# Expert feed-forward of layer 0: the hidden-remainder subtraction for ten early blocks moved from VectorE to GpSimd, and the schedule that splits expert weights into high and low halves made earlier

A Trainium2 kernel in raw Bass, reviewed for correctness before it was run.

## The reference

~~~python
import numpy as np
import jax
import jax.numpy as jnp
def _softmax(x, axis=-1):
    return jax.nn.softmax(x, axis=axis)
def _gelu(x):
    return jax.nn.gelu(x, approximate=True)
def _silu(x):
    return jax.nn.silu(x)
def _sigmoid(x):
    return jax.nn.sigmoid(x)
def _layernorm(x, axis=-1, eps=1e-05):
    m = jnp.mean(x, axis=axis, keepdims=True)
    v = jnp.var(x, axis=axis, keepdims=True)
    return (x - m) / jnp.sqrt(v + eps)
def _scatter_add(tgt, idx, src, axis=0):
    return tgt.at[idx].add(src)
def _segment_sum(src, seg, n):
    return jax.ops.segment_sum(src, seg, n)
kernel_name = 'mk_xattn_ffn_d2_seqx_r4_5a370c'
def setup_inputs(seed: int=0):
    np.random.seed(seed)
    _w = jnp.asarray
    def _rec_inputs():
        import jax
        import jax.numpy as jnp
        _rk = jax.random.key(seed)
        x = -0.0003929 + 0.9999 * jax.random.normal(jax.random.fold_in(_rk, 1), (32, 128, 256), jnp.float32)
        _lenS = 128 - jax.random.randint(jax.random.fold_in(_rk, 7), (32,), 0, max(1, 128 // 4) + 1, jnp.int32)
        _lenS2 = 128 - jax.random.randint(jax.random.fold_in(_rk, 8), (32,), 0, max(1, 128 // 4) + 1, jnp.int32)
        _ctx_1024P = jax.random.normal(jax.random.fold_in(_rk, 11), (32, 16, 256), jnp.float32)
        _ctx_1024c = jax.random.dirichlet(jax.random.fold_in(_rk, 511), 0.3 * jnp.ones((16,), jnp.float32), (32, 128))
        _ctx_1024t = jnp.einsum('bsk,bkd->bsd', _ctx_1024c, _ctx_1024P)
        _ctx_1024t = _ctx_1024t * jax.lax.rsqrt(jnp.mean(jnp.square(_ctx_1024t)) + 1e-12) * 0.953939
        ctx_1024 = 2.81802e-05 + 1.00001 * (_ctx_1024t + 0.3 * jax.random.normal(jax.random.fold_in(_rk, 611), (32, 128, 256), jnp.float32))
        _validS = jnp.arange(128)[None, :] < _lenS[:, None]
        _validS2 = jnp.arange(128)[None, :] < _lenS2[:, None]
        _causal = jnp.tril(jnp.ones((128, 128), dtype=bool))
        mask_BxS_bk1 = jnp.broadcast_to(_validS[:, :], (32, 128))
        return (x, ctx_1024, mask_BxS_bk1)
    x, ctx_1024, mask_BxS_bk1 = _rec_inputs()
    def _L0_xattn_setup():
        import jax, jax.numpy as jnp
        import numpy as np
        B, L, D = (4, 1024, 256)
        key = jax.random.key(seed)
        k1, k2 = jax.random.split(key)
        Q = jax.random.normal(k1, (B, L, D), dtype=jnp.float32)
        K = jax.random.normal(k2, (B, L, D), dtype=jnp.float32)
        return {'Q': Q, 'K': K}
    _L0_xattn_all = _L0_xattn_setup()
    _L0_xattn_in = {k: v for k, v in _L0_xattn_all.items() if k in ()}
    del _L0_xattn_all
    def _L0_ffn_setup():
        import jax, jax.numpy as jnp
        import numpy as np
        TOP_K = 2
        key = jax.random.key(seed)
        k1, k2, k3, k4 = jax.random.split(key, 4)
        B, T, D, H, E = (2, 512, 256, 512, 8)
        x = jax.random.normal(k1, (B, T, D), dtype=jnp.float32)
        w12 = jax.random.normal(k2, (E, 2 * H, D), dtype=jnp.float32) * D ** (-0.5)
        w3 = jax.random.normal(k3, (E, D, H), dtype=jnp.float32) * H ** (-0.5)
        gate_w = jax.random.normal(k4, (E, D), dtype=jnp.float32) * D ** (-0.5)
        return {'x': x, 'w12': w12, 'w3': w3, 'gate_w': gate_w}
    _L0_ffn_all = _L0_ffn_setup()
    _L0_ffn_in = {k: v for k, v in _L0_ffn_all.items() if k in ('w12', 'w3', 'gate_w')}
    del _L0_ffn_all
    def _L1_xattn_setup():
        import jax, jax.numpy as jnp
        import numpy as np
        B, S, D = (16, 512, 256)
        NEG_BIG = 1000000000.0
        key0 = jax.random.key(seed)
        kq, kk, kv, km = jax.random.split(key0, 4)
        query = jax.random.normal(kq, (B, S, D), dtype=jnp.float32)
        key = jax.random.normal(kk, (B, S, D), dtype=jnp.float32)
        value = jax.random.normal(kv, (B, S, D), dtype=jnp.float32)
        mask = jax.random.randint(km, (B, S), 0, 2).astype(jnp.bool_)
        return {'query': query, 'key': key, 'value': value, 'mask': mask}
    _L1_xattn_all = _L1_xattn_setup()
    _L1_xattn_in = {k: v for k, v in _L1_xattn_all.items() if k in ()}
    del _L1_xattn_all
    def _L1_ffn_setup():
        import jax, jax.numpy as jnp
        import numpy as np
        EPS = 1e-05
        def rmsnorm(x):
            var = jnp.mean(jnp.square(x), axis=-1, keepdims=True)
            return x * jax.lax.rsqrt(var + 1e-06)
        def activation_quant(x):
            scale = 127.0 / jnp.clip(jnp.max(jnp.abs(x), axis=-1, keepdims=True), EPS, None)
            return jnp.clip(jnp.round(x * scale), -128, 127) / scale
        def weight_quant(w):
            scale = 1.0 / jnp.clip(jnp.mean(jnp.abs(w)), EPS, None)
            return jnp.clip(jnp.round(w * scale), -1, 1) / scale
        def bitlinear(x, w, b):
            xn = rmsnorm(x)
            xq = xn + jax.lax.stop_gradient(activation_quant(xn) - xn)
            wq = w + jax.lax.stop_gradient(weight_quant(w) - w)
            return jnp.einsum('bsi,oi->bso', xq, wq) + b
        key = jax.random.key(seed)
        k1, k2, k3 = jax.random.split(key, 3)
        B, S, D, H = (4, 512, 256, 1024)
        x = jax.random.normal(k1, (B, S, D), dtype=jnp.float32)
        w1 = jax.random.normal(k2, (H, D), dtype=jnp.float32) * D ** (-0.5)
        b1 = jnp.zeros((H,), dtype=jnp.float32)
        w2 = jax.random.normal(k3, (D, H), dtype=jnp.float32) * H ** (-0.5)
        b2 = jnp.zeros((D,), dtype=jnp.float32)
        return {'x': x, 'w1': w1, 'b1': b1, 'w2': w2, 'b2': b2}
    _L1_ffn_all = _L1_ffn_setup()
    _L1_ffn_in = {k: v for k, v in _L1_ffn_all.items() if k in ('w1', 'b1', 'w2', 'b2')}
    del _L1_ffn_all
    return {'x': x, 'ctx_1024': ctx_1024, 'mask_BxS_bk1': mask_BxS_bk1, 'L0_ffn_w12': _L0_ffn_in['w12'], 'L0_ffn_w3': _L0_ffn_in['w3'], 'L0_ffn_gate_w': _L0_ffn_in['gate_w'], 'L1_ffn_w1': _L1_ffn_in['w1'], 'L1_ffn_b1': _L1_ffn_in['b1'], 'L1_ffn_w2': _L1_ffn_in['w2'], 'L1_ffn_b2': _L1_ffn_in['b2']}
def reference(x, ctx_1024, mask_BxS_bk1, L0_ffn_w12, L0_ffn_w3, L0_ffn_gate_w, L1_ffn_w1, L1_ffn_b1, L1_ffn_w2, L1_ffn_b2):
    import jax
    import jax.numpy as jnp
    def _L0_xattn_ref(Q, K):
        import jax, jax.numpy as jnp
        import numpy as np
        B, L, D = (4, 1024, 256)
        scores = jnp.einsum('btd,bsd->bts', K, K)
        Lq = Q.shape[1]
        mask = jnp.tril(jnp.ones((Lq, Lq), dtype=scores.dtype))
        scores = scores * mask[None, :, :]
        Q_proj = jnp.einsum('bts,bsd->btd', scores, Q)
        return Q + Q_proj
    def _L0_ffn_ref(x, w12, w3, gate_w):
        import jax, jax.numpy as jnp
        import numpy as np
        TOP_K = 2
        E = gate_w.shape[0]
        H = w3.shape[-1]
        scores = jnp.einsum('btd,ed->bte', x, gate_w)
        topk_scores, topk_idx = jax.lax.top_k(scores, TOP_K)
        topk_probs = jax.nn.softmax(topk_scores, axis=-1)
        total_probs = jnp.sum(jax.nn.one_hot(topk_idx, E, dtype=topk_probs.dtype) * topk_probs[..., None], axis=-2)
        h12 = jnp.einsum('btd,ehd->bteh', x, w12)
        h1, h2 = (h12[..., :H], h12[..., H:])
        hidden = jax.nn.silu(h1) * h2
        expert_out = jnp.einsum('bteh,edh->bted', hidden, w3)
        y = jnp.sum(total_probs[..., None] * expert_out, axis=-2)
        return y
    def _L1_xattn_ref(query, key, value, mask):
        import jax, jax.numpy as jnp
        import numpy as np
        B, S, D = (16, 512, 256)
        NEG_BIG = 1000000000.0
        d = query.shape[-1]
        scale = 1.0 / jnp.sqrt(jnp.asarray(d, dtype=query.dtype))
        e = jnp.einsum('bid,bjd->bij', query, key) * scale
        m = mask.astype(query.dtype)[:, :, None]
        e = e - (1.0 - m) * NEG_BIG
        a = jax.nn.softmax(e, axis=-1)
        return jnp.einsum('bij,bjd->bid', a, value)
    def _L1_ffn_ref(x, w1, b1, w2, b2):
        import jax, jax.numpy as jnp
        import numpy as np
        EPS = 1e-05
        def rmsnorm(x):
            var = jnp.mean(jnp.square(x), axis=-1, keepdims=True)
            return x * jax.lax.rsqrt(var + 1e-06)
        def activation_quant(x):
            scale = 127.0 / jnp.clip(jnp.max(jnp.abs(x), axis=-1, keepdims=True), EPS, None)
            return jnp.clip(jnp.round(x * scale), -128, 127) / scale
        def weight_quant(w):
            scale = 1.0 / jnp.clip(jnp.mean(jnp.abs(w)), EPS, None)
            return jnp.clip(jnp.round(w * scale), -1, 1) / scale
        def bitlinear(x, w, b):
            xn = rmsnorm(x)
            xq = xn + jax.lax.stop_gradient(activation_quant(xn) - xn)
            wq = w + jax.lax.stop_gradient(weight_quant(w) - w)
            return jnp.einsum('bsi,oi->bso', xq, wq) + b
        h = bitlinear(x, w1, b1)
        h = jax.nn.gelu(h, approximate=False)
        return bitlinear(h, w2, b2)
    x = x + _L0_xattn_ref(_layernorm(x, axis=-1), ctx_1024)
    x = x + _L0_ffn_ref(_layernorm(x, axis=-1), L0_ffn_w12, L0_ffn_w3, L0_ffn_gate_w)
    x = x + _L1_xattn_ref(_layernorm(x, axis=-1), ctx_1024, ctx_1024, mask_BxS_bk1)
    x = x + _L1_ffn_ref(_layernorm(x, axis=-1), L1_ffn_w1, L1_ffn_b1, L1_ffn_w2, L1_ffn_b2)
    return x
_drawn_inputs = setup_inputs
def setup_inputs(seed=0):
    import zlib
    import numpy as np
    out = dict(_drawn_inputs(seed))
    spreads = {'L1_ffn_b1': (0.0, 2.0), 'L1_ffn_b2': (0.0, 2.0)}
    factors = {'L0_ffn_w12': 8.0,
     'L0_ffn_w3': 8.0,
     'L0_ffn_gate_w': 8.0,
     'L1_ffn_w1': 64.0,
     'L1_ffn_w2': 64.0}
    for name, (base, spread) in spreads.items():
        noise = np.random.default_rng([zlib.crc32(name.encode()), seed]).standard_normal(out[name].shape)
        drawn = base * np.exp(spread * noise) if base else spread * noise
        out[name] = jnp.asarray(drawn.astype(out[name].dtype))
    for name, factor in factors.items():
        out[name] = (out[name] * factor).astype(out[name].dtype)
    return out
~~~

## The kernel before

This version passed the check below.

Parts that the change does not touch are left out, as marked.

~~~python
from contextlib import ExitStack
from functools import partial
from itertools import islice
import concourse.bass as bass
from concourse import mybir
ALU = mybir.AluOpType
ACT = mybir.ActivationFunctionType
DT = mybir.dt
F32, F32R, F16, BF16 = DT.float32, DT.float32r, DT.float16, DT.bfloat16
I32, U32, U8 = DT.int32, DT.uint32, DT.uint8
AX_X = mybir.AxisListType.X
P = 128
T = 32
D = 256
DC = D // P
E = 8
H = 512
HC = H // P
F = 1024
FC = F // P
Q = 4
NQ = T // Q
R = 2 * Q
NR = T // R
NB = 2 * T + E - 1
REGION = T * P + P
SPARE = E * REGION
Z_ROWS = SPARE + (E - 1) * P
ZP = 14
HANDED = 8
ZW = 2 * D + 8
PAD = NB * P
TOKENS = PAD + 2 * T * P
SOON = 20
NB1 = 32
EARLY = 16
KEPT = 48
ROWS_AT, SUMS_AT, NORMS_AT = (56, 58, 63, 67), 54, 64
WEIGH = 8
ZB = 4
READ = 8
LN_EPS = 1e-5
RMS_EPS = 1e-6
QUANT_EPS = 1e-5
NEG_BIG = 1e9
Z_SCALE = 1024.0
ROUND = 1.5 * 2.0 ** 23
LOW_MID = 0x4600
ROUND_LOW = ROUND + LOW_MID
LOW_STEP = 256.0
LOW_OFFSET = 6.0
RSQRT_SEED = 0x5F3759DF
HUGE = 3e38
def after(eng, sem, count):
    if not (isinstance(count, int) and count <= 0):
        eng.wait_ge(sem, count)
def apart(eng, sem, count):
    if isinstance(count, int):
        after(eng, sem, count)
    else:
        eng.wait_ge(sem, count)
        eng.nop(nofuse=True)
class Chain:
    def __init__(self, eng, sem, start):
        self.eng, self.sem, self.start, self.n = eng, sem, start, 0
    def post(self, ins):
        ins.then_inc(self.sem, 1)
        self.n += 1
    def join(self):
        self.eng.wait_ge(self.sem, self.start + self.n)
    def link(self, ins):
        self.post(ins)
# ... lines 73 to 106 left out
VARIANCE_N = 8
RSQRT_N = 11
# ... lines 109 to 113 left out
def build(nc, x, turned, c_rows, c_turned, mask, w12, w3, gate, w1, b1, w2, b2, out):
    z_rows = nc.dram_tensor("z_rows", (Z_ROWS, ZW // 2), I32, kind="Internal").ap()
    token_rows = nc.dram_tensor("rows_of_tokens", (TOKENS, D), F32, kind="Internal").ap()
    b1_rows = nc.dram_tensor("b1_part_rows", (2, F), F32, kind="Internal").ap()
    whole = ExitStack()
    with whole:
        def sbw(name, shape, dt):
            return whole.enter_context(nc.sbuf_tensor(name, shape, dt))
        def sem(name):
            return whole.enter_context(nc.semaphore(name))
        PS = whole.enter_context(nc.psum_tensor("banks", [P, 8, 512], F32))
# ... lines 125 to 131 left out
        def sbm(name, shape, dt):
            return moe.enter_context(nc.sbuf_tensor(name, shape, dt))
# ... lines 134 to 144 left out
        with nc.Block() as block:
# ... lines 146 to 162 left out
            def _(dve):
                first_layer[4](dve)
                second_layer[4](dve)
def raw_of(W, at):
    flat = W.rearrange("p s a c h -> p s (a c h)").bitcast(F32)
    return flat[:, at, :].rearrange("p s n -> p (s n)")
def part_of(W, at, part):
    return W[:, at, part, :, :].rearrange("p s c h -> p (s c h)")
def layer0(nc, beside, sem, sbm, PS, X1, ident, ident16, rowmask, zp, W12, W3, blk_slot, blk_row,
           blk_scale, z_rows, token_rows, xd, turned, gate, mask, w12, w3):
# ... lines 173 to 184 left out
    rows = []
    def block_values(eng, table, j, most):
        _, found = nc.values_load_multi_w_load_instructions(
            table[0:1, j:min(j + READ, NB)], engines=(eng,), min_val=0, max_val=most,
            skip_runtime_bounds_check_because="sums of counts that are at most the number of rows or experts")
        return found
    st = ExitStack()
    with st:
        def sb(name, shape, dt=F32):
            return st.enter_context(nc.sbuf_tensor(name, shape, dt))
# ... lines 195 to 197 left out
        g = sb("hidden_T", [P, H])
        gh = sb("hidden_T_high", [P, 2, H], F16)
        gl = sb("hidden_T_low", [P, 2, H], F16)
        cT = win[:, :, :, :, :].rearrange("p u a c h -> p (u a c h)").bitcast(F32).rearrange("p (t d) -> p t d", t=2 * Q)
        junk = zturn[:, :, :, :].rearrange("p z c t -> p (z c t)").bitcast(BF16).rearrange("p (n d) -> p n d", n=2)
# ... lines 203 to 228 left out
        order = sb("slots_by_rank", [P, 2 * E], I32)
        late_work = work[:, 2 * D + 2 * E:2 * D + 2 * E + 4 * (T - SOON) * E].rearrange("p (k t e) -> p k t e", k=4, e=E)
        y = work[:, 0:Q * (D + E)].rearrange("p (u d) -> p u d", u=Q)
        z = work[:, Q * (D + E):Q * (D + E) + 2 * D].rearrange("p (u d) -> p u d", u=2)
# ... lines 233 to 242 left out
        LG = sb("logits", [P, T, E])
# ... lines 244 to 253 left out
        w_in = [sem(f"w_of_expert_in{e}") for e in range(E)]
        gm_in = sem("gate_and_mask_in")
        ones_made, made, set_up = sem("ones_made"), sem("constants_made"), sem("set_up")
        x_stat, y_made, norms_made = sem("x_stat"), sem("y_made"), sem("norms_made")
        sc_made, sm_made, qp_made, x1_made, x1_stat = (sem(n) for n in (
            "scores_made", "scores_masked", "qproj_made", "x1_made", "x1_stat"))
        z_made, zh_made, zl_made, lg_made = (sem(n) for n in (
            "z_made", "z_high_made", "z_low_made", "logits_made"))
        g_summed, xg_made, xg_kept, yg_made, gap_made = (sem(n) for n in (
            "gate_summed", "x_by_gate_made", "x_by_gate_kept", "y_by_gate_made", "gaps_scaled"))
        picked, ranked, put, tables = sem("picked"), sem("ranked"), sem("places_put"), sem("block_tables")
        spread_made = sem("block_values_spread")
        scattered = [sem(f"z_scattered{k}") for k in range(ZP)]
        tails = sem("tails_zeroed")
        exped, told_put = sem("gap_exped"), sem("told_put")
        squared, totalled, scaled = sem("moe_w_squared"), sem("moe_w_totalled"), sem("moe_w_scaled")
        w_high, w_low = sem("w12_and_w3_high"), sem("w_low")
        z_in = [sem(f"z_turned{n}") for n in range(ZB)]
        h1_made, h2_made, s_made, g_made = (sem("moe_" + n) for n in ("h1", "h2", "silu", "hidden"))
        win_made = sem("moe_w12_of_block")
        gh_made, gl_made, yo_made, ye_made = (sem("moe_" + n) for n in ("hidden_high", "hidden_low", "y", "ye"))
        told_got, weighed = sem("told_got"), sem("rows_weighed")
        handed = [sem(f"rows_handed{k}") for k in range(HANDED)]
        all_handed = sem("all_rows_handed")
        SCALE = 13
        FIRST_LINKS, SECOND_LINKS = 17, 19
        SET_UP = 9
        NORM, LATE_NORM = 17, VARIANCE_N + RSQRT_N + 3
        PICK, PUT = 13, 7
        MADE = 18
        ORDERED, SPREAD1, TABLE1 = 16, 25, 29
        SPREAD2, TABLE2 = TABLE1 + 28, TABLE1 + 32
        TAILS = 16 * (E + 2)
        batches = ((0, 4, None, None), (4, 8, None, None), (8, 14, 0, 4), (14, 20, 4, 8), (20, 26, 8, 14),
                   (26, 32, 14, 20), (32, 32, 20, 32))
        batch_step = {1: 1, 2: 6, 3: 10, 4: 16, 5: 22}
        spans, col_x, col_z, batch_x, batch_z = [], {}, {}, {}, {}
        n = 0
        for b, (x0, x1, z0, z1) in enumerate(batches):
            lo = n
            for t in range(x0, x1):
                col_x[t], batch_x[t], n = n, b, n + 1
            for t in range(z0 or 0, z1 or 0):
                col_z[t], batch_z[t], n = n, b, n + 1
            spans.append((lo, n))
        x_stat_step = {0: (4, 8), 2: (8, 9), 3: (9, 11), 4: (11, 12), 5: (12, 14), 6: (14, 16), 7: (16, 17), 8: (17, 18),
                       9: (18, 20), 10: (20, 21), 11: (21, 22), 12: (22, 23), 13: (23, 24), 14: (24, 26)}
        x_stat_step.update({t - 11: (t, t + 1) for t in range(26, T)})
        z_step = {t: t + 7 if t < 8 else t + 9 for t in range(SOON)}
        z_tiles = {s0: [t for t in z_step if z_step[t] == s0] for s0 in range(T + 1)}
        late_z = {t - 10: t for t in range(SOON, T)}
        ROUTES = ((0, 4), (4, 8), (8, 14), (14, 20), (20, 32))
        route_end = [t1 for t0, t1 in ROUTES]
        LAST = len(ROUTES) - 1
        SOON_ROUTES = route_end.index(SOON) + 1
        pieces = []
        for t0, t1 in ROUTES:
            cuts = [t0] + [t for t in range(t0 + 1, t1) if t % ZP == 0] + [t1]
            pieces.append(list(zip(cuts[:-1], cuts[1:])))
        pieces_done = [sum(len(p) for p in pieces[:r + 1]) for r in range(len(ROUTES))]
        route_of = {t: r for r, (t0, t1) in enumerate(ROUTES) for t in range(t0, t1)}
        SPARE_BANK = 5
        UP_BANKS = (1, 2, 3, 4, 0)
        rank_bank = [7] * LAST + [SPARE_BANK]
        w12_step = {0: 0, 3: 1, 5: 2, 8: 3, 10: 4, 12: 5, 14: 6, 16: 7}
        w3_step = {2: 0, 4: 1, 7: 2, 9: 3, 11: 4, 13: 5, 15: 6, 17: 7}
        x_step = {1: 4, 4: 5, 7: 6, 10: 7}
        w12_square = {5: 0, 8: 1, 11: 2, 14: 3, 16: 4, 18: 5, 21: 6, 23: 7}
        w3_square = {6: 0, 9: 1, 12: 2, 15: 3, 17: 4, 19: 5, 22: 6, 24: 7}
        TOTAL_STEP = 25
        TABLE_STEP = 27
        LOWS = ((0, 0, 768), (0, 768, 1536), (0, 1536, 2048), (1, 0, 256), (1, 256, 1024))
        NLOW = len(LOWS)
        HIGHS = ((0, 0, 1024), (0, 1024, 2048), (1, 0, 1024))
        high_step = {28: (0, 0), 29: (0, 1), 31: (1, 0)}
        low_step = {29: ((0, 0),), 30: ((0, 1), (0, 2))}
        high_at = {4 * k - 7 + n: (k, n) for k in range(2, E) for n in range(3)}
        low_at = {0: ((1, 2),), 1: ((1, 3), (1, 4))}
        for k in range(2, E):
            low_at.update({4 * k - 6: ((k, 0),), 4 * k - 5: ((k, 1),), 4 * k - 4: ((k, 2), (k, 3)), 4 * k - 3: ((k, 4),)})
        RANK_AT, EXP_AT, PUT_AT, TABLE_AT, SPREAD_AT = 8, 9, 10, 13, 22
        MOVED = [32 * len(range(k, T, ZP)) for k in range(ZP)]
        def moved(j):
            return 16 * (j // HANDED) + 16
        def kept_at(j):
            return j % T if j < KEPT else EARLY + j % (T - EARLY)
        def kept_before(j):
            return j - T if j < KEPT + T - EARLY else j - (T - EARLY)
        def up_bank(j, half):
            return PS[:, UP_BANKS[(2 * j + half) % len(UP_BANKS)], :]
        def z_of(t):
            return z[:, t % 2, :] if t < SOON else late_z3[:, t % 3, :]
        def normed(b):
            return NORM * (b + 1) if b < len(batches) - 1 else NORM * b + LATE_NORM
        def x_row(t):
            return X1[:, t, :]
        def raw(kind, at):
            return raw_of((W12, W3)[kind], at)
        def part(kind, at, which):
            return part_of((W12, W3)[kind], at, which)
        def slots_by_rank(eng):
            _, found = nc.values_load_multi_w_load_instructions(
                order[0:1, :], engines=(eng,), min_val=0, max_val=E,
                skip_runtime_bounds_check_because="numbers of experts, or of the slot beside theirs")
            return [bass.ds(n, 1) for n in found[E:]], [bass.ds(n, 1) for n in found[0:E]]
        def sync(sp):
# ... lines 360 to 402 left out
            for k in range(ZP):
                sp.wait_ge(scattered[k], 32 * len(range(k, SOON, ZP)))
            for j in range(ZB):
                load(j)
# ... lines 407 to 411 left out
            for j in range(ZB, NB):
# ... lines 413 to 417 left out
                if j == NB1 - 2 * ZB:
                    sp.wait_ge(tables, TABLE1 + 1)
                    _, tail = nc.values_load_multi_w_load_instructions(
                        tail_row[0:1, :], engines=(mybir.EngineType.SP,), min_val=0, max_val=SPARE - P,
                        skip_runtime_bounds_check_because="a region's first row and its count of rows, at most the number of rows")
                    for e in range(E):
                        sp.dma_start(z_rows[bass.ds(tail[e], P), :], zeros).then_inc(tails, 16)
# ... lines 425 to 435 left out
                if j % READ == 0:
                    after(sp, weighed, WEIGH * (j // READ))
                    for n in range(j, min(j + READ, NB)):
                        load_told(n)
        def gpsimd(pool):
# ... lines 441 to 478 left out
            def hand_out(j):
                pool.wait_ge(weighed, WEIGH * (j // READ + 1))
                pool.wait_ge(ye_made, j + 1)
                after(pool, handed[j % HANDED], moved(j - HANDED) if j >= HANDED else 0)
                pool.indirect_dma_start(token_rows[:, :], bass.IndirectOffsetOnAxis(ap=dest[:, j:j + 1], axis=0),
                                        X1[:, kept_at(j), :], None, compute_op=ALU.add).then_inc(handed[j % HANDED], 16)
            def late_norms():
                b = len(batches) - 1
                lo, hi = spans[b]
                pool.wait_ge(norms_made, NORM * b)
                pool.wait_ge(x1_stat, batches[b][3])
                ch = Chain(pool, norms_made, NORM * b)
                m, gap, vr, r, u = (a[:, lo:hi] for a in (msum, mdif, var, rst, tmp))
                for _ in variance(pool, ch, stt[:, lo:hi, :], m, gap, vr, 1.0, LN_EPS):
                    pass
                for _ in rsqrt_small(pool, ch, r, vr, u, gap):
                    pass
                ch.post(pool.tensor_scalar(m, m, -1.0, None, ALU.mult))
                ch.link(pool.tensor_tensor(nsc[:, lo:hi], r, unit[:, lo:hi], ALU.mult))
                ch.post(pool.tensor_tensor(nbi[:, lo:hi], m, nsc[:, lo:hi], ALU.mult))
                assert ch.n == LATE_NORM, ch.n
            def low_late_z(t):
                pool.wait_ge(zl_made, t)
                pool.wait_ge(zh_made, t + 1)
                pool.tensor_tensor(zp[:, t % ZP, D // 2:D].bitcast(F16), z_of(t), zp[:, t % ZP, 0:D // 2].bitcast(F16), ALU.subtract)\
                    .then_inc(zl_made, 1)
            for t in range(SOON):
                scatter(t)
            late_norms()
            low_late_z(SOON)
            for t in range(SOON, T):
                if t + 1 < T:
                    low_late_z(t + 1)
                scatter(t)
            for k in range(ZP):
                pool.wait_ge(scattered[k], MOVED[k])
            pool.sem_inc(tails, 16)
            for g0 in range(NQ):
                pool.wait_ge(rows_in[g0], 32)
            pool.wait_ge(zeroed, 16 * NQ)
            for j in range(NB):
                hand_out(j)
                if j == NORMS_AT:
                    beside["norms"](pool)
            for j in range(NB - HANDED, NB):
                pool.wait_ge(handed[j % HANDED], moved(j))
            pool.sem_inc(all_handed, 1)
        def scalar(act):
            a = nc.scalar
            def square(e, n, count):
                after(act, squared, count - 1)
                act.wait_ge(w_in[e], 32)
                at = slice(e, e + 1)
                a.activation(junk[:, count % 2, :], raw(0, at)[:, n * 2 * H:(n + 1) * 2 * H] if n < 2 else raw(1, at), ACT.Square, accum_out=ss[:, 3 * e + n:3 * e + n + 1]).then_inc(squared, 1)
            def high_w(k, kind):
                after(act, w_low, NLOW * k - (3, 0)[kind] if k else 0)
                a.activation(part(kind, to[k], 0), raw(kind, own_slot[k]), ACT.Copy,
                             scale=by_rank[:, 7 + kind, k:k + 1]).then_inc(w_high, 1)
# ... lines 537 to 547 left out
            def make_z(t):
                after(act, zl_made, t - 1 if t < SOON else t - 2)
                act.wait_ge(norms_made, normed(batch_z[t]))
                c = col_z[t]
# ... lines 552 to 566 left out
            def round_g(j, u):
                after(act, yo_made, j - 1)
                act.wait_ge(g_made, j + 1)
                a.activation(gh[:, u, :], g[:, :], ACT.Copy).then_inc(gh_made, 1)
            def keep_y(j, u):
                if j < T:
                    act.wait_ge(rows_in[j // Q], 32)
                else:
                    n = kept_before(j)
                    act.wait_ge(handed[n % HANDED], moved(n))
                act.wait_ge(weighed, WEIGH * (j // READ + 1))
                act.wait_ge(yo_made, j + 1)
                a.activation(X1[:, kept_at(j), :], PS[:, 6 + u, 0:D], ACT.Copy, scale=weight[:, j:j + 1]).then_inc(ye_made, 1)
            count = 0
# ... lines 581 to 605 left out
            for j in range(NB):
# ... lines 607 to 619 left out
                if j == 0:
                    high_w(1, 1)
                if j in high_at:
                    high_part(*high_at[j])
            beside["q"](act)
            keep_y(NB - 1, (NB - 1) % 2)
        def tensor(pe):
# ... lines 627 to 668 left out
            def spread_out(again):
                n = NB - NB1 if again else NB1
                pe.wait_ge(tables, SPREAD2 if again else SPREAD1)
                pe.matmul(PS[:, SPARE_BANK if again else 6, 0:6 * n], ones[0:n, :], spread_of(again)[0:n, :, :].rearrange("p c j -> p (c j)"),
                          start=True, stop=True).then_inc(spread_made, 1)
            def may_go_up(j):
                if j < NB:
                    pe.wait_ge(win_made, j + 1)
                    after(pe, s_made, j - 1)
                    after(pe, g_made, j - 2)
                    pe.wait_ge(z_in[j % ZB], 16 * (j // ZB) + 16)
            def up(j, u):
                for half, done in ((0, h1_made), (1, h2_made)):
                    if j == 0 and half == 1:
                        pe.wait_ge(x1_made, T - 1)
                        pe.wait_ge(lg_made, T - 1)
                    for hc in range(HC):
                        at = half * H + hc * P
                        n = 0
                        for c in range(DC):
                            for zpart, wp in ((0, 0), (1, 0), (0, 1)):
                                k = zpart * DC + c
                                mm = pe.matmul(up_bank(j, half)[:, hc * P:(hc + 1) * P],
                                               win[:, u, wp, c, at:at + P], zturn[:, j % ZB, k, :],
                                               start=(n == 0), stop=(n == 3 * DC - 1))
                                n += 1
                    mm.then_inc(done, 1)
            def down(j, u, e):
                pe.wait_ge(gl_made, j + 1)
                after(pe, ye_made, j - 1)
                n = 0
                for c in range(HC):
                    for gg, wp in ((gh, 1), (gh, 0), (gl, 0)):
                        mm = pe.matmul(PS[:, 6 + u, 0:D], gg[:, u, c * P:(c + 1) * P],
                                       W3[:, e, wp, c, :].rearrange("p a d -> p (a d)"),
                                       start=(n == 0), stop=(n == 3 * HC - 1))
                        n += 1
                        if n == 3 * HC - 2:
                            may_go_up(j + 3)
                mm.then_inc(yo_made, 1)
            pe.wait_ge(made, MADE)
            pe.wait_ge(gm_in, 32)
            for c in range(DC):
                mm = pe.matmul(PS[:, 7, 0:E], ones[:, :], gT[:, c, :], start=(c == 0), stop=(c == DC - 1))
            mm.then_inc(g_summed, 1)
            pe.wait_ge(set_up, SET_UP)
            for s0 in range(T + 1):
                if s0 - 3 in route_end:
                    rank(route_end.index(s0 - 3))
                if s0 < T:
# ... lines 719 to 752 left out
        def spread_of(again):
            n = NB - NB1 if again else NB1
            home = work[:, 2 * E * T:] if again else s[:, E * T:]
            return home[:, 0:6 * n].rearrange("p (c j) -> p c j", c=6)
        def vector(dve):
# ... lines 758 to 792 left out
            def norms(b):
# ... lines 794 to 802 left out
                ch.post(v.tensor_tensor(m, s_in[:, :, 1], s_in[:, :, 4], ALU.add))
                ch.post(v.tensor_tensor(gap, s_in[:, :, 1], s_in[:, :, 4], ALU.subtract))
                ch.post(v.tensor_tensor(vr, s_in[:, :, 2], s_in[:, :, 5], ALU.add))
                yield
# ... lines 807 to 884 left out
            def low_w(k, n):
# ... lines 886 to 888 left out
                else:
                    dve.wait_ge(w_high, 4 + 3 * (k - 2) + (1 if n == 0 else 2 + kind))
                after(dve, w_low, NLOW * k - (3, 2, 2, 0, 0)[n] if k else 0)
                v.scalar_tensor_tensor(out=part(kind, to[k], 1)[:, c0:c1], in0=raw(kind, own_slot[k])[:, c0:c1],
                                       scalar=by_rank[:, 7 + kind, k:k + 1], in1=part(kind, to[k], 0)[:, c0:c1],
                                       op0=ALU.mult, op1=ALU.subtract).then_inc(w_low, 1)
            def route_work(r):
                if r == LAST:
# ... lines 897 to 966 left out
            def tell_tails():
                dve.wait_ge(put, PUT * len(ROUTES))
                v.tensor_copy(tail_row[:, :], next_row[:, len(ROUTES) % 2, :]).then_inc(tables, 1)
            def block_tables():
                n = NB1
# ... lines 972 to 1024 left out
                ch.join()
                ch.post(v.tensor_tensor(lead[:, 0:E], blocks, bend, ALU.subtract))
                ch.post(v.tensor_tensor(hot[:, 0:E], own_j[:, 0:1].broadcast_to([P, E]), bend, ALU.is_ge))
                ch.post(v.tensor_scalar(lead[:, E:E + 1], bend[:, E - 1:E], -1.0, None, ALU.mult))
# ... lines 1029 to 1032 left out
                ch.join()
                ch.post(v.tensor_scalar(taken, lead[:, 0:E], float(NB1), 0.0, ALU.add, ALU.max))
                ch.post(v.tensor_reduce(found, hot[:, 0:E], AX_X, ALU.add))
                yield
# ... lines 1037 to 1039 left out
                ch.post(v.tensor_tensor(hot, exp_e[:, 0:E + 1], found.broadcast_to([P, E + 1]), ALU.is_equal))
                ch.post(v.tensor_tensor(taken, taken, blocks, ALU.min))
                yield
                ch.join()
# ... lines 1044 to 1066 left out
            def late_tables():
                n = NB - NB1
                K = 2 * E
# ... lines 1070 to 1082 left out
                ch = Chain(dve, tables, TABLE1 + 1)
                dve.wait_ge(put, PUT * len(ROUTES))
                ch.post(v.tensor_tensor(counts, next_row[:, :, :], exp_base[:, 0:E].unsqueeze(1).broadcast_to([P, 2, E]),
                                        ALU.subtract))
                yield
                for k in range(2):
# ... lines 1089 to 1103 left out
                ch.join()
                ch.post(v.tensor_tensor(halves(length), ends_of[:, 1:3, :], ends_of[:, 0:2, :], ALU.subtract))
                yield
                ch.join()
# ... lines 1108 to 1110 left out
                ch.post(v.tensor_tensor(hot[:, 0:K], own_j[:, 0:1].broadcast_to([P, K]), bend, ALU.is_ge))
                ch.post(v.tensor_tensor(lead[:, 0:K], length, bend, ALU.subtract))
                ch.post(v.tensor_scalar(lead[:, K:K + 1], bend[:, K - 1:K], -1.0, None, ALU.mult))
                ch.post(v.tensor_scalar(by_rank[:, 0, :], by_rank[:, 2, :], float(REGION), None, ALU.mult))
# ... lines 1115 to 1136 left out
                ch.post(v.scalar_tensor_tensor(out=own[:, 0:1], in0=led, scalar=float(P), in1=own[:, 0:1],
                                               op0=ALU.mult, op1=ALU.add))
                yield
                ch.join()
                ch.post(v.tensor_tensor(spread[0:n, :, :], ident[0:n, 0:n].unsqueeze(1).broadcast_to([n, 6, n]),
                                        own[0:n, :].unsqueeze(2).broadcast_to([n, 6, n]), ALU.mult))
                assert TABLE1 + 1 + ch.n == SPREAD2, ch.n
                yield
                dve.wait_ge(spread_made, 2)
                keep_tables(ch, PS[:, SPARE_BANK, 0:6 * n], slice(NB1, NB))
                assert TABLE1 + 1 + ch.n == TABLE2, ch.n
            def hold(j, u):
                if j % READ == 0 and j:
                    if j == NB1:
                        dve.wait_ge(tables, TABLE2)
                    e[:] = block_values(mybir.EngineType.DVE, blk_slot, j, E)
                dve.wait_ge(w_low, NLOW * min(E, (j - 1) // 4 + 1) if j >= 2 else 3)
                after(dve, h2_made, j - 1)
                v.tensor_copy(win[:, u, :, :, :].rearrange("p a c h -> p (a c h)"),
                              W12[:, bass.ds(e[j % READ], 1), :, :, :].rearrange("p b a c h -> p (b a c h)")).then_inc(win_made, 1)
            def hidden(j, u):
                after(dve, gl_made, j)
                dve.wait_ge(s_made, j + 1)
                dve.wait_ge(h2_made, j + 1)
                v.scalar_tensor_tensor(out=g[:, :], in0=up_bank(j, 1), scalar=blk_scale[:, 1, j:j + 1],
                                       in1=s[:, :], op0=ALU.mult, op1=ALU.mult).then_inc(g_made, 1)
            def rest_g(j, u):
                after(dve, yo_made, j - 1)
                dve.wait_ge(gh_made, j + 1)
                if j == 0:
                    dve.wait_ge(w_low, NLOW)
                v.tensor_tensor(gl[:, u, :], g[:, :], gh[:, u, :], ALU.subtract).then_inc(gl_made, 1)
            def weigh(b):
                cols = slice(READ * b, min(READ * b + READ, NB))
                n = cols.stop - cols.start
                ch = Chain(dve, weighed, WEIGH * b)
                dve.wait_ge(told_got, 16 * cols.stop)
                ch.post(v.tensor_tensor(hit[:, 0:n], told_in[:, cols, 1], blk_code[:, cols], ALU.is_equal))
                ch.link(v.tensor_scalar(share[:, 0:n], told_in[:, cols, 2], 1.0, None, ALU.add))
                ch.post(v.scalar_tensor_tensor(out=aim[:, 0:n], in0=hit[:, 0:n], scalar=-float(T * P),
                                               in1=told_in[:, cols, 0], op0=ALU.mult, op1=ALU.add))
                ch.post(v.reciprocal(share[:, 0:n], share[:, 0:n]))
                ch.link(v.tensor_tensor(hit[:, 0:n], hit[:, 0:n], told_in[:, cols, 2], ALU.max))
                ch.post(v.tensor_tensor(dest[:, cols], aim[:, 0:n], spill[:, cols], ALU.max))
                ch.link(v.tensor_tensor(share[:, 0:n], share[:, 0:n], blk_scale[:, 2, cols], ALU.mult))
                ch.link(v.tensor_tensor(weight[:, cols], hit[:, 0:n], share[:, 0:n], ALU.mult))
# ... lines 1183 to 1185 left out
            for b, (x0, x1, z0, z1) in enumerate(batches):
                if z1:
                    v.memset(unit[:, col_z[z0]:col_z[z1 - 1] + 1], (0.375 if z1 < T else 1.0) * Z_SCALE).then_inc(set_up, 1)
            dve.wait_ge(gm_in, 32)
            dve.wait_ge(g_summed, 1)
            v.tensor_scalar(gmean[:, :], PS[:, 7, 0:E], 1.0 / (D * Z_SCALE), None, ALU.mult).then_inc(set_up, 1)
            dve.wait_ge(set_up, SET_UP - 2)
            v.scalar_tensor_tensor(out=gT[:, :, :], in0=gT[:, :, :], scalar=1.0 / Z_SCALE,
                                   in1=gmean[:, :].unsqueeze(1).broadcast_to([P, DC, E]), op0=ALU.mult,
                                   op1=ALU.subtract).then_inc(set_up, 1)
            v.tensor_scalar(rowmask[:, :], mf[:, :], -NEG_BIG, NEG_BIG, ALU.mult, ALU.add).then_inc(set_up, 1)
            dve.wait_ge(set_up, SET_UP)
# ... lines 1198 to 1208 left out
            for s0 in range(T + 1):
                b = [b for b in batch_step if batch_step[b] == s0]
                norm_links = norms(b[0]) if b else iter(())
                if s0 - 1 in route_end:
                    choice_links = choose(route_end.index(s0 - 1))
# ... lines 1214 to 1243 left out
                if 2 <= s0:
                    x1_moments(s0 - 2)
                if s0 == min(low_step):
                    dve.wait_ge(tables, ORDERED)
                    own_slot, to = slots_by_rank(mybir.EngineType.DVE)
# ... lines 1249 to 1274 left out
            hold(2, 0)
            rest_g(0, 0)
            for j in range(NB):
                u = j % 2
# ... lines 1279 to 1283 left out
                if j == TABLE_AT:
                    advance(put_links, PUT)
                    put_told(LAST)
                    tell_tails()
                    table = late_tables()
                    table_links = islice(table, SECOND_LINKS)
                if j == SPREAD_AT:
                    advance(table_links, SECOND_LINKS)
                if j == SPREAD_AT + 2:
                    advance(table, 1)
                if j + 3 < NB:
                    hold(j + 3, 1 - u)
                    if j < SPREAD_AT:
                        more(j)
                if j + 1 < NB:
                    hidden(j + 1, 1 - u)
                    if j < SPREAD_AT:
                        more(j)
                for piece in low_at.get(j, ()):
                    low_w(*piece)
                if j + 1 < NB:
                    rest_g(j + 1, 1 - u)
                    if j < SPREAD_AT:
                        more(j)
                if j == 0:
                    weigh(0)
                if (j + 2) % READ == 0 and j + 2 < NB:
                    weigh((j + 2) // READ)
                if SUMS_AT <= j < SUMS_AT + EARLY:
                    beside["sum"](dve, j - SUMS_AT)
    return sync, gpsimd, scalar, tensor, vector, all_handed, rows_in, w_in, [32] * R, work, win_made, ye_made
RB = 2 * R
def layer1(nc, beside, sem, PS, X1, ident, ident16, rowmask, zp, token_rows, cd, ctd, b1, b1_rows, b2, w1, w2, od, steps_done, x_in, c_in, c_before, late_tile, held, handed_on):
    W_PARTS, MAGIC = 4, 4
    quarters = [(n, q) for n in range(2) for q in range(W_PARTS)]
    size_at = {16 + m: quarters[2 * m:2 * m + 2] for m in range(W_PARTS)}
    round_at = {21 + m: quarters[2 * m:2 * m + 2] for m in range(W_PARTS)}
    sign_at = {22 + m: [nq] for m, nq in enumerate(quarters)}
    st = ExitStack()
    with st:
        def sb(name, shape, dt=F32):
            return st.enter_context(nc.sbuf_tensor(name, shape, dt))
        w1q = sb("w1_ternary", [P, DC, F], F16)
# ... lines 1327 to 1369 left out
        LINKS = VARIANCE_N + RSQRT_N + 3
        NORM_N = VARIANCE_N + RSQRT_N
        def normed(b):
            return LINKS * (b + 1)
        NORMS = ((0, R), (R, EARLY), (EARLY, EARLY + Q), (EARLY + Q, EARLY + R), (EARLY + R, T))
# ... lines 1375 to 1402 left out
        RS = 12
        HB = tuple((t, t + Q) for t in range(0, T - Q, Q)) + ((T - Q, T - Q // 2), (T - Q // 2, T))
        h_batch = [[t0 <= t < t1 for t0, t1 in HB].index(True) for t in range(T)]
        h_ended = {t1: n for n, (t0, t1) in enumerate(HB)}
        NORMED = tuple((t, t + R) for t in range(0, T, R))
        L1, L2 = 7, 4
        LATE = 9
        SIZE_AT, HEAD = 22, 3
        XT, BT, YS, SC = 7, 6, (5, 0), (2, 6)
        def low_half(a):
            return a.bitcast(F16).rearrange("p (d two) -> p d two", two=2)[:, :, 0]
        def at(i, k):
            return bass.ds(R * i + k, 1)
        def x_row(i, k):
            return X1[:, at(i, k), :].rearrange("p a d -> p (a d)")
        by_token = token_rows[PAD:, :].rearrange("(n p t) d -> p n t d", n=2, p=P)
        def second_rows(t):
            g = t // Q
            return early_rows[g % 2][:, t % Q, :] if t < EARLY else rows[:, t - EARLY, :]
        def load_own(sp, g):
            sp.dma_start(X1[:, Q * g:Q * g + Q, :], by_token[:, 0, Q * g:Q * g + Q, :]).then_inc(x_in[g], 16)
        def load_second(sp, g):
            home = early_rows[g % 2] if Q * g < EARLY else rows[:, Q * g - EARLY:Q * g - EARLY + Q, :]
            if Q * g < EARLY:
                after(sp, x2_own, Q * (g - 1))
# ... lines 1428 to 1472 left out
        if True:
# ... lines 1474 to 1774 left out
            def vector(dve):
# ... lines 1776 to 1790 left out
                def moments_x3(i, k):
                    apart(dve, x3_made, R * i + (k + 1))
                    v.bn_stats(st3[:, at(i, k), :].rearrange("p a s -> p (a s)"), x_row(i, k)).then_inc(x3_stat, 1)
                def group(i):
                    for k in range(R):
# ... lines 1796 to 1833 left out
                def b1_parts():
                    dve.wait_ge(b1_moved, 16)
                    v.tensor_copy(bhl[:, 0, :], b1c[:, :]).then_inc(b3_made, 1)
                    dve.wait_ge(b3_made, 1)
                    v.tensor_tensor(bhl[:, 1, :], b1c[:, :], bhl[:, 0, :].bitcast(F32), ALU.subtract).then_inc(b3_made, 1)
                def mean_of(n):
                    dve.wait_ge(w_total, n + 1)
# ... lines 1841 to 1956 left out
def kernel(x, ctx_1024, mask_BxS_bk1, L0_ffn_w12, L0_ffn_w3, L0_ffn_gate_w, L1_ffn_w1, L1_ffn_b1, L1_ffn_w2, L1_ffn_b2):
# ... lines 1958 to 1978 left out
    for name, a in laid.items():
        a = np.ascontiguousarray(a)
        arrays[f"in_{name}"] = a
        args.append(nc.dram_tensor(f"in_{name}", a.shape, mybir.dt.from_np(a.dtype), kind="ExternalInput").ap())
    out = nc.dram_tensor("out", (P, T, D), F32, kind="ExternalOutput").ap()
# ... lines 1984 to 1987 left out
~~~

## The change

For blocks 4 to 13 the remainder `gl = g - gh` is computed on GpSimd, which is otherwise waiting before the late scatters, so VectorE has fewer instructions per block. A new semaphore `gl_pool` counts these, and `low_rows` picks the right semaphore and count for the TensorE and VectorE readers. With the freed VectorE time, the low-half splits of the expert weights are packed into fewer, earlier block steps through `LOW_AT`. The ScalarE high-half splits in `high_at` move forward to stay ahead of them.

~~~diff
--- before.py
+++ after.py
@@ -271,8 +271,9 @@
         z_in = [sem(f"z_turned{n}") for n in range(ZB)]
         h1_made, h2_made, s_made, g_made = (sem("moe_" + n) for n in ("h1", "h2", "silu", "hidden"))
         win_made = sem("moe_w12_of_block")
         gh_made, gl_made, yo_made, ye_made = (sem("moe_" + n) for n in ("hidden_high", "hidden_low", "y", "ye"))
+        gl_pool = sem("moe_hidden_low_by_pool")
         told_got, weighed = sem("told_got"), sem("rows_weighed")
         handed = [sem(f"rows_handed{k}") for k in range(HANDED)]
         all_handed = sem("all_rows_handed")
         SCALE = 13
@@ -321,17 +322,29 @@
         w12_square = {5: 0, 8: 1, 11: 2, 14: 3, 16: 4, 18: 5, 21: 6, 23: 7}
         w3_square = {6: 0, 9: 1, 12: 2, 15: 3, 17: 4, 19: 5, 22: 6, 24: 7}
         TOTAL_STEP = 25
         TABLE_STEP = 27
+        POOL_LOW = range(4, 14)
         LOWS = ((0, 0, 768), (0, 768, 1536), (0, 1536, 2048), (1, 0, 256), (1, 256, 1024))
         NLOW = len(LOWS)
         HIGHS = ((0, 0, 1024), (0, 1024, 2048), (1, 0, 1024))
         high_step = {28: (0, 0), 29: (0, 1), 31: (1, 0)}
         low_step = {29: ((0, 0),), 30: ((0, 1), (0, 2))}
-        high_at = {4 * k - 7 + n: (k, n) for k in range(2, E) for n in range(3)}
+        LOW_AT = (2, 5, 8, 11, 15, 19)
+        high_at = {LOW_AT[k - 2] - 1 + n - (1 if k > 2 else 0): (k, n) for k in range(2, E) for n in range(3)}
         low_at = {0: ((1, 2),), 1: ((1, 3), (1, 4))}
         for k in range(2, E):
-            low_at.update({4 * k - 6: ((k, 0),), 4 * k - 5: ((k, 1),), 4 * k - 4: ((k, 2), (k, 3)), 4 * k - 3: ((k, 4),)})
+            at = LOW_AT[k - 2]
+            if k < 6:
+                low_at.update({at: ((k, 0), (k, 1)) if k > 2 else ((k, 0),), at + 1: ((k, 2),) if k > 2 else ((k, 1),),
+                               at + 2: ((k, 3), (k, 4)) if k > 2 else ((k, 2), (k, 3), (k, 4))})
+            else:
+                low_at.update({at: ((k, 0),), at + 1: ((k, 1),), at + 2: ((k, 2), (k, 3)), at + 3: ((k, 4),)})
+        def low_rows(eng, j):
+            if j in POOL_LOW:
+                eng.wait_ge(gl_pool, j - POOL_LOW[0] + 1)
+            else:
+                after(eng, gl_made, j + 1 - min(max(j - POOL_LOW[0], 0), len(POOL_LOW)))
         RANK_AT, EXP_AT, PUT_AT, TABLE_AT, SPREAD_AT = 8, 9, 10, 13, 22
         MOVED = [32 * len(range(k, T, ZP)) for k in range(ZP)]
         def moved(j):
             return 16 * (j // HANDED) + 16
@@ -496,17 +509,24 @@
                 ch.post(pool.tensor_scalar(m, m, -1.0, None, ALU.mult))
                 ch.link(pool.tensor_tensor(nsc[:, lo:hi], r, unit[:, lo:hi], ALU.mult))
                 ch.post(pool.tensor_tensor(nbi[:, lo:hi], m, nsc[:, lo:hi], ALU.mult))
                 assert ch.n == LATE_NORM, ch.n
+            def rest_g(j):
+                after(pool, yo_made, j - 1)
+                pool.wait_ge(gh_made, j + 1)
+                pool.tensor_tensor(gl[:, j % 2, :], g[:, :], gh[:, j % 2, :], ALU.subtract).then_inc(gl_pool, 1)
             def low_late_z(t):
                 pool.wait_ge(zl_made, t)
                 pool.wait_ge(zh_made, t + 1)
                 pool.tensor_tensor(zp[:, t % ZP, D // 2:D].bitcast(F16), z_of(t), zp[:, t % ZP, 0:D // 2].bitcast(F16), ALU.subtract)\
                     .then_inc(zl_made, 1)
             for t in range(SOON):
                 scatter(t)
             late_norms()
-            low_late_z(SOON)
+            for j in POOL_LOW:
+                rest_g(j)
+                if j == 11:
+                    low_late_z(SOON)
             for t in range(SOON, T):
                 if t + 1 < T:
                     low_late_z(t + 1)
                 scatter(t)
@@ -693,9 +713,9 @@
                                                start=(n == 0), stop=(n == 3 * DC - 1))
                                 n += 1
                     mm.then_inc(done, 1)
             def down(j, u, e):
-                pe.wait_ge(gl_made, j + 1)
+                low_rows(pe, j)
                 after(pe, ye_made, j - 1)
                 n = 0
                 for c in range(HC):
                     for gg, wp in ((gh, 1), (gh, 0), (gl, 0)):
@@ -1154,9 +1174,10 @@
                 after(dve, h2_made, j - 1)
                 v.tensor_copy(win[:, u, :, :, :].rearrange("p a c h -> p (a c h)"),
                               W12[:, bass.ds(e[j % READ], 1), :, :, :].rearrange("p b a c h -> p (b a c h)")).then_inc(win_made, 1)
             def hidden(j, u):
-                after(dve, gl_made, j)
+                if j:
+                    low_rows(dve, j - 1)
                 dve.wait_ge(s_made, j + 1)
                 dve.wait_ge(h2_made, j + 1)
                 v.scalar_tensor_tensor(out=g[:, :], in0=up_bank(j, 1), scalar=blk_scale[:, 1, j:j + 1],
                                        in1=s[:, :], op0=ALU.mult, op1=ALU.mult).then_inc(g_made, 1)
@@ -1301,9 +1322,10 @@
                         more(j)
                 for piece in low_at.get(j, ()):
                     low_w(*piece)
                 if j + 1 < NB:
-                    rest_g(j + 1, 1 - u)
+                    if j + 1 not in POOL_LOW:
+                        rest_g(j + 1, 1 - u)
                     if j < SPREAD_AT:
                         more(j)
                 if j == 0:
                     weigh(0)
~~~

## The check

The check is the build for the chip, then a run in the instruction-level simulator with its race detector on. The run must end, and the outputs must be finite and agree with the reference within bounds. The ways it can end:

A. it passes
B. a data race: two accesses to the same memory (SBUF, PSUM or DRAM) that nothing orders, a PSUM bank conflict among them
C. a semaphore race: a wait that different increments can meet, or an increment or clear that is not ordered with a wait and can change what the wait sees
D. deadlock or hang: instructions wait on each other for ever, whether the build finds the cycle, the simulator stops, or the run times out
E. NaN or inf turns up in an output or on the way
F. wrong values: finite, but they differ from the reference by more than the check allows
G. a read of memory that was never written or still holds another tile's data, or an access out of bounds
H. the build refuses the kernel: no space, an operand or instruction that the hardware rules do not allow, or a check of the builder such as low-precision accumulation
I. the chip stops the program with an error

## The review, before the run

**GpSimd remainder.** VectorE increments `gl_made` for blocks 0 to 3 and then from 14 on. GpSimd increments `gl_pool` ten times.
- `low_rows(3)` waits `gl_made` 4, `low_rows(4)` waits `gl_pool` 1, `low_rows(13)` waits `gl_pool` 10, and `low_rows(14)` waits `gl_made` 15 - 10 = 5. All counts match.
- `g` is a single buffer. `hidden(j)` waits `low_rows(dve, j - 1)`, so GpSimd has read it before it is overwritten.
- `gl[:, j % 2]` is protected by `after(pool, yo_made, j - 1)`, which covers `down(j-2)`. The handovers at 4 and 14 are ordered through TensorE.
- `gh` is rewritten by `round_g(j+2)` only after `yo_made` j+1. That `down` waited on `gl_pool`.
- The operands are `g`, `gh` and `gl`, all in SBUF. The Trainium skill's GPSIMD page forbids PSUM to this engine, so this is legal.

**GpSimd order.** `low_late_z(SOON)` now follows `rest_g(11)`. `make_z(23)`, at ScalarE step 13, is the first to need `zl_made` 21. `rest_g(11)` needs only earlier work, `yo_made` 10 from TensorE and `gh_made` 12 from ScalarE, so there is no cycle.

**`low_at`.** The keys are 0, 1; 2–4; 5–7; 8–10; 11–13; 15–18; 19–22, with no repeats. Rank k must be complete before `hold(4k+1)`, which is issued at step 4k-2. The last pieces fall at 4, 7, 10, 13, 18, 22, against limits 5, 9, 13, 17, 21, 25. This is safe.

**`high_at` deserves the least trust.** The key is `LOW_AT[k - 2] - 1 + n - (1 if k > 2 else 0)`.
- k=2 gives 2-1+n = 1, 2, 3.
- k=3 gives 5-1-1+n = 3, 4, 5.
- The others give 6–8, 9–11, 13–15, 17–19.

Key 3 occurs twice. The comprehension keeps the later entry, so `(2, 2)` is replaced by `(3, 0)`. Seventeen entries remain instead of eighteen. The high half of W3 for the rank-2 expert is never written.

**What the waits see.** `w_high` has four increments from `high_w`. The parts then raise it to 5 with (2,0), 6 with (2,1) and 7 with (3,0). At VectorE step 4, `low_w(2, 3)` waits for 4 + 0 + 3 = 7. `(3,0)` satisfies that, so the instruction runs.

Its `in1=part(kind, to[k], 0)[:, c0:c1]` is then not a high half. The `w_low` waits show that slot `to[k]` previously held rank k-1's raw weights. Those are float32, as `raw_of` bitcasts them, and here they are read as float16.

The low 16 bits of each float32 mantissa are close to random, because w3 is a normal draw times 512^-0.5 and the factor 8.0. About one in 32 of those halves has an all-ones float16 exponent, nearly always a NaN. Over 128 partitions and 512 such words that is roughly two thousand NaNs. The subtraction writes NaN into the low half, and TensorE later multiplies by both halves for every rank-2 block.

The bytes were loaded by DMA and the accesses are ordered, so this is neither an unwritten read nor a race.

**Later consequence.** `w_high` ends at 4 + 17 = 21. `low_w(7, 3)`, at VectorE step 21, waits for 4 + 15 + 3 = 22, which never arrives. If the NaN at step 4 does not stop the run, VectorE hangs there. Between these points each wait is met by the following part. For example, (5,3) at step 13 waits 16, which is (6,0) at ScalarE step 13. No earlier deadlock appears.

**Order of the two symptoms.** Non-finite values appear at step 4 and the starved wait at step 21. A simulator that checks values as instructions execute reports the NaN first. One that checks only outputs reports the hang.

**Build.** One more semaphore is used and there are no new tensors. Names and shapes are consistent.

Chances: A 2%, B 2%, C 1%, D 36%, E 54%, F 3%, G 1%, H 1%, I 0%.

Forecast: E

## The result

The version produced NaN or inf.

~~~text
NonfiniteError: w3_slots has 510 nan elements, 1.556396484375%
~~~

## The repair

A later version passed the same check. Against the failing version:

~~~diff
--- before.py
+++ after.py
@@ -324,25 +324,24 @@
         TOTAL_STEP = 25
         TABLE_STEP = 27
         POOL_LOW = range(4, 14)
         LOWS = ((0, 0, 768), (0, 768, 1536), (0, 1536, 2048), (1, 0, 256), (1, 256, 1024))
         NLOW = len(LOWS)
         HIGHS = ((0, 0, 1024), (0, 1024, 2048), (1, 0, 1024))
         high_step = {28: (0, 0), 29: (0, 1), 31: (1, 0)}
         low_step = {29: ((0, 0),), 30: ((0, 1), (0, 2))}
         LOW_AT = (2, 5, 8, 11, 15, 19)
-        high_at = {LOW_AT[k - 2] - 1 + n - (1 if k > 2 else 0): (k, n) for k in range(2, E) for n in range(3)}
+        high_at = {LOW_AT[k - 2] - 1 + n: (k, n) for k in range(2, E) for n in range(3)}
         low_at = {0: ((1, 2),), 1: ((1, 3), (1, 4))}
         for k in range(2, E):
             at = LOW_AT[k - 2]
             if k < 6:
-                low_at.update({at: ((k, 0), (k, 1)) if k > 2 else ((k, 0),), at + 1: ((k, 2),) if k > 2 else ((k, 1),),
-                               at + 2: ((k, 3), (k, 4)) if k > 2 else ((k, 2), (k, 3), (k, 4))})
+                low_at.update({at: ((k, 0),), at + 1: ((k, 1), (k, 2)), at + 2: ((k, 3), (k, 4))})
             else:
                 low_at.update({at: ((k, 0),), at + 1: ((k, 1),), at + 2: ((k, 2), (k, 3)), at + 3: ((k, 4),)})
         def low_rows(eng, j):
             if j in POOL_LOW:
                 eng.wait_ge(gl_pool, j - POOL_LOW[0] + 1)
             else:
                 after(eng, gl_made, j + 1 - min(max(j - POOL_LOW[0], 0), len(POOL_LOW)))
         RANK_AT, EXP_AT, PUT_AT, TABLE_AT, SPREAD_AT = 8, 9, 10, 13, 22
         MOVED = [32 * len(range(k, T, ZP)) for k in range(ZP)]
~~~

## Which parts matter

Each of these was run through the same check:

- only the part of the repair at lines 333 to 333 (from `high_at = {LOW_AT[k - 2] - 1 + n - (1 if k > 2 else 0): (k, n) for k i`) of the failing version: passed the check
- only the part of the repair at lines 338 to 339 (from `low_at.update({at: ((k, 0), (k, 1)) if k > 2 else ((k, 0),), at + 1: (`) of the failing version: produced NaN or inf, as before

## Why

The fault is the key expression `high_at = {LOW_AT[k - 2] - 1 + n - (1 if k > 2 else 0): (k, n) for k in range(2, E) for n in range(3)}`. With `LOW_AT = (2, 5, 8, 11, 15, 19)`, k=2 gets keys 1, 2, 3 and k=3 gets 3, 4, 5. Later ranks get 6–8, 9–11, 13–15 and 17–19.

Key 3 is produced twice, and a dict comprehension keeps the last value. `(2, 2)` is lost to `(3, 0)`. By `HIGHS`, part 2 is the whole W3 high half, so ScalarE never writes that half for rank 2.

The count semaphore does not catch this.
- Four `high_w` calls bring `w_high` to 4. Counting one increment per part (the body of `high_part` is left out), `(2, 0)` makes 5, `(2, 1)` makes 6 and `(3, 0)` makes 7.
- `low_at` puts `((k, 2), (k, 3), (k, 4))` of k=2 at trip 4. There `low_w(2, 3)` waits for `4 + 3 * (k - 2) + (1 if n == 0 else 2 + kind)`, which is 4 + 0 + 3 = 7.
- The wait is met by an increment that belongs to another expert's W12 part.

VectorE then reads `in1=part(kind, to[k], 0)[:, c0:c1]`, which still holds older bytes. The `w_low` waits indicate that they are the previous rank's raw float32 weights, here read as float16.

The message fits this closely. 510 elements at 1.556396484375 % means 32768 elements, which is 128 partitions times 256 columns. That is exactly piece 3, `(1, 0, 256)`. Piece 4 would have 98304 elements. A `W3` operand of `down` is 128 by 256 too, but by the `w_low` wait in `hold` a rank-2 block comes after `low_w(2, 3)`.

Half of those float16 values are the low 16 bits of float32 words, and their bits are nearly random. One in 32 has an all-ones exponent, so 16384 / 32 = 512 are expected, nearly all NaN. The tool counted 510.

**The repair.** Removing `- (1 if k > 2 else 0)` gives keys 1–3, 4–6, 7–9, 10–12, 14–16 and 18–20. All eighteen are distinct, so `(2, 2)` is issued again, and each `w_high` count again stands for the part it was written for. The run with only line 333 passed. This is a cure: the missing write is restored.

The two `low_at` lines (338 to 339) have nothing to do with the fault. Alone they left the NaN as before, because `(2, 2)` was still dropped. They only move when the low pieces are issued. The GpSimd remainder, `gl_pool` and `low_rows` stay unchanged in the passing version.

**Not settled.**
- The message does not say whether the check fired on the operand read or on the result written. Both are in the W3 storage and have the same size.
- The contents of `order`, which define `to[k]`, are left out, so the previous owner of the slot is inferred from the waits and from the NaN rate.
- By the same count, `w_high` would end at 4 + 17 = 21, while `low_w(7, 3)` at trip 21 waits for 22. The run stopped earlier, so that hang is not run.

## On a chip

It would do harm: the code leaves rank 2's W3 high half unwritten, so the low half computed from it would contain NaN, with nothing shown on trn2 that would stop it. By the counts in the code, VectorE would later wait for a `w_high` of 22 that never comes, and the Trainium skill's page on debugging hangs lists an unsatisfiable semaphore wait as a cause of a hang. Neither was run on a chip.

## The review in hindsight

The forecast and the cause were right. The deciding step was to evaluate the key expression for every k and n: "Key 3 occurs twice. The comprehension keeps the later entry". Counting `w_high` up to 7 then showed that the wait in `low_w(2, 3)` is met by the wrong part, which put the NaN at trip 4, ahead of the starved wait at trip 21.

One estimate covers more than the message does. "roughly two thousand NaNs" is for all 1024 columns of the high half, and the message is about one instruction's operand. The first instruction to touch it is piece 3, with 256 columns, for which the same arithmetic gives 512. The tool reported 510. `LOWS` had that width in plain sight.

The 36 % left on a hang rested on not knowing whether the checker looks at values as instructions run. The code does not show that, but the list of endings names a NaN or inf "on the way" under E.

## What to carry to other kernels

When a schedule is a dict built by a comprehension, expand all its keys and compare their number with the number of work items: here 18 items gave 17 keys, and one write vanished without a build error. A semaphore that only counts does not say which piece was done, so a dropped producer can let a consumer through on the next producer's increment. After such a change, match each wait value to the particular instruction that raises the count to it, and check that the final total reaches the largest wait.
